# A change to a kernel

A Trainium2 kernel in Tile. Each change is traced through the code before it is run; then its result is given, and at the end why.

## The inputs

The reference program's inputs, by name, type and shape:

~~~text
x: float32 [4, 64, 64, 96]
L0_conv_in_proj_w: float32 [384, 96]
L0_conv_conv_w: float32 [192, 1, 3, 3]
L0_conv_conv_b: float32 [192]
L0_conv_x_proj_weight: float32 [4, 38, 192]
L0_conv_dt_projs_weight: float32 [4, 192, 6]
L0_conv_dt_projs_bias: float32 [4, 192]
L0_conv_A_logs: float32 [768, 16]
L0_conv_Ds: float32 [768]
L0_conv_out_norm_w: float32 [192]
L0_conv_out_norm_b: float32 [192]
L0_conv_out_proj_w: float32 [96, 192]
L1_conv_in_proj_w: float32 [384, 96]
L1_conv_conv_w: float32 [192, 1, 3, 3]
L1_conv_conv_b: float32 [192]
L1_conv_x_proj_weight: float32 [4, 38, 192]
L1_conv_dt_projs_weight: float32 [4, 192, 6]
L1_conv_dt_projs_bias: float32 [4, 192]
L1_conv_A_logs: float32 [768, 16]
L1_conv_Ds: float32 [768]
L1_conv_out_norm_g: float32 [192]
L1_conv_out_norm_b: float32 [192]
L1_conv_out_proj_w: float32 [96, 192]
L2_attn_Wqkv: float32 [96, 288]
L2_attn_bqkv: float32 [288]
L2_attn_Wff: float32 [96, 96]
L2_attn_bff: float32 [96]
L2_ffn_W1: float32 [384, 96]
L2_ffn_b1: float32 [384]
L2_ffn_W2: float32 [96, 384]
L2_ffn_b2: float32 [96]
L3_attn_Wqkv: float32 [96, 288]
L3_attn_bqkv: float32 [288]
L3_attn_Wff: float32 [96, 96]
L3_attn_bff: float32 [96]
L3_ffn_W1: float32 [384, 96]
L3_ffn_b1: float32 [384]
L3_ffn_W2: float32 [96, 384]
L3_ffn_b2: float32 [96]
~~~

## The kernel

This version passes the check below. Parts that the changes do not touch are left out, as marked.

~~~python
from contextlib import ExitStack
import concourse.bass as bass
import concourse.tile as tile
from concourse import mybir
from concourse._compat import with_exitstack
from concourse.masks import make_identity
F32 = mybir.dt.float32
BF16 = mybir.dt.bfloat16
F16 = mybir.dt.float16
E5M2 = mybir.dt.float8e5
AF = mybir.ActivationFunctionType
ALU = mybir.AluOpType
PSUM = bass.MemoryType.PSUM
DRAM = bass.MemoryType.DRAM
NB = 4
HW = 64
L = HW * HW
C = 96
DI = 192
D0 = 128
D1 = DI - D0
NS = 16
R = 6
K = 4
NP = 32 * 3
ND = 2 * 2 * NS
NC = ND + 2 * R
BR = slice(2 * NS, ND)
T = 1024
NG = 2
LAG = 3
OWN, SHARED = "VAVAVAVGVAVAVAVG", "VVVGVAVGVVVGVAVG"
NT = L // 128
HID = 4 * C
EPS = 1e-5
P_CONV, P_CB, P_A, P_DTB, P_D = 0, 9, 10, 10 + K * NS, 14 + K * NS
P_ALL = 18 + K * NS
class InOrder:
    def __init__(self, tc):
        for name in ("tensor", "vector", "scalar", "gpsimd"):
            setattr(self, name, InOrderEngine(tc, getattr(tc.nc, name)))
        self.sync = tc.nc.sync
class InOrderEngine:
    def __init__(self, tc, engine):
        self.tc, self.engine = tc, engine
    def __getattr__(self, op):
        def traced(*args, **kwargs):
            return self.tc.keep_in_program_order(getattr(self.engine, op)(*args, **kwargs))
        return traced
def rstd_of(nc, pool, var, shape, tag, half):
    ve = pool.tile(shape, F32, name=f"{tag}_ve")
    nc.vector.tensor_scalar(ve, var, EPS, None, ALU.add)
    rs = pool.tile(shape, F32, name=f"{tag}_rs")
    nc.gpsimd.tensor_tensor(rs, ve, half, ALU.pow)
    return rs
def scan_layer(tc, cst, ident, half, x_src, x_dst, zg, w):
    nc = tc.nc
    with ExitStack() as layer:
        pw = layer.enter_context(tc.tile_pool(name="s_w", bufs=1))
        pu = layer.enter_context(tc.tile_pool(name="s_u", bufs=1))
        py = layer.enter_context(tc.tile_pool(name="s_y", bufs=2, space=DRAM))
        par = pw.tile([128, 2, P_ALL], F32, name="par")
        nc.sync.dma_start(out=par, in_=w["par"].rearrange("s p c -> p s c"))
        wi = pw.tile([C, 2 * DI], F32, name="wi")
        nc.sync.dma_start(out=wi, in_=w["wi"])
        amat = pw.tile([128, 2, K * NS], F32, name="amat")
        nc.scalar.activation(amat, par[:, :, P_A : P_A + K * NS], AF.Exp)
        nc.vector.tensor_scalar(amat, amat, -1.0, None, ALU.mult)
        dsum = pw.tile([128, 2, 1], F32, name="dsum")
        nc.vector.tensor_reduce(dsum, par[:, :, P_D : P_D + K], mybir.AxisListType.X, ALU.add)
        for pr in range(NB // 2):
            u = [pu.tile([128, L], F32, name=f"u{j}", tag=f"u{j}") for j in range(3)]
            y = py.tile([2, L, DI], F32, name="y")
            scan_inputs(tc, cst, ident, half, x_src, zg, par, wi, pr, u)
            scan_pair(tc, cst, ident, par, amat, dsum, w, u, y)
            scan_outputs(tc, ident, half, x_src, x_dst, zg, w, pr, y)
def scan_inputs(tc, cst, ident, half, x_src, zg, par, wi, pr, u):
    nc = tc.nc
    with ExitStack() as stage:
        pa = stage.enter_context(tc.tile_pool(name="a", bufs=1))
        p2 = stage.enter_context(tc.tile_pool(name="a2", bufs=3))
        pp = stage.enter_context(tc.tile_pool(name="a_ps", bufs=2, space=PSUM))
        diag = pa.tile([128, 2, 9, 128], F32, name="diag")
        for s in range(2):
            for tap in range(9):
                eng = nc.vector if tap % 2 else nc.gpsimd
                eng.tensor_scalar(diag[:, s, tap], ident, par[:, s, P_CONV + tap : P_CONV + tap + 1], None, ALU.mult)
        def padded(name):
            img = pa.tile([128, HW + 2, HW + 2], F32, name=name, tag=name)
            nc.gpsimd.memset(img[:, 0], 0.0)
            nc.gpsimd.memset(img[:, HW + 1], 0.0)
            nc.gpsimd.memset(img[:, 1 : HW + 1, 0:1], 0.0)
            nc.gpsimd.memset(img[:, 1 : HW + 1, HW + 1 : HW + 2], 0.0)
            return img
        def conv(img, s, out):
            for c in range(8):
                ps = pp.tile([128, 8, HW], F32, name="cps", tag="mm", bufs=4)
                for tap in range(9):
                    dy, dx = divmod(tap, 3)
                    nc.tensor.matmul(
                        ps,
                        diag[:, s, tap],
                        img[:, 8 * c + dy : 8 * c + dy + 8, dx : dx + HW],
                        start=(tap == 0),
                        stop=(tap == 8),
                    )
                nc.scalar.activation(
                    out[:, 512 * c : 512 * c + 512],
                    ps.rearrange("p h w -> p (h w)"),
                    AF.Silu,
                    bias=par[:, s, P_CB : P_CB + 1],
                )
        both = padded("img_both")
        for i in range(2):
            b = 2 * pr + i
            xn = pa.tile([C, L], F32, name="xn", tag="xn")
            stats = p2.tile([C, 8, 6], F32, name="stats")
            for g in range(8):
                xt = p2.tile([128, 4, C], F32, name="xt")
                at = b * L + g * 512
                nc.sync.dma_start(out=xt, in_=x_src[at : at + 512, :].rearrange("(j p) c -> p j c", p=128))
                ps = pp.tile([C, 512], F32, name="tps", tag="tp")
                for j in range(4):
                    nc.tensor.transpose(ps[:, 128 * j : 128 * j + 128], xt[:, j], ident)
                nc.scalar.copy(xn[:, 512 * g : 512 * g + 512], ps)
                nc.vector.bn_stats(stats[:, g], ps)
            mv = p2.tile([C, 2], F32, name="mv")
            nc.vector.bn_aggr(mv, stats.rearrange("c g s -> c (g s)"))
            gm = pp.tile([C, 1], F32, name="gm", tag="tp")
            nc.tensor.matmul(gm, cst["group"], mv[:, 0:1], start=True, stop=True)
            mean = p2.tile([C, 1], F32, name="mean")
            nc.vector.tensor_copy(mean, gm)
            dev = p2.tile([C, 1], F32, name="dev")
            nc.vector.tensor_tensor(dev, mv[:, 0:1], mean, ALU.subtract)
            spread = p2.tile([C, 1], F32, name="spread")
            nc.vector.scalar_tensor_tensor(spread, dev, dev, mv[:, 1:2], ALU.mult, ALU.add)
            gv = pp.tile([C, 1], F32, name="gv", tag="tp")
            nc.tensor.matmul(gv, cst["group"], spread, start=True, stop=True)
            rs = rstd_of(nc, p2, gv, [C, 1], "gn", half[:C, 0:1])
            for g in range(4):
                cols = slice(1024 * g, 1024 * g + 1024)
                nc.vector.tensor_scalar(xn[:, cols], xn[:, cols], mean, rs, ALU.subtract, ALU.mult)
            own = padded("img_own")
            for c in range(8):
                rows = slice(1 + 8 * c, 9 + 8 * c)
                ps = pp.tile([128, 8, HW], F32, name="ips", tag="mm", bufs=4)
                nc.tensor.matmul(ps, wi[:, :D0], xn[:, 512 * c : 512 * c + 512], start=True, stop=True)
                nc.vector.tensor_copy(own[:, rows, 1 : HW + 1], ps)
                half_rows = slice(D1 * i, D1 * i + D1)
                ps = pp.tile([128, 8, HW], F32, name="ips", tag="mm", bufs=4)
                nc.tensor.matmul(ps[half_rows], wi[:, D0:DI], xn[:, 512 * c : 512 * c + 512], start=True, stop=True)
                nc.vector.tensor_copy(both[half_rows, rows, 1 : HW + 1], ps[half_rows])
            for g in range(8):
                zs = p2.tile([128, 4, DI], F32, name="zs")
                for h in range(2):
                    ps = pp.tile([128, 2, DI], F32, name="zps", tag="z")
                    for j in range(2):
                        at = 512 * g + 256 * h + 128 * j
                        nc.tensor.matmul(ps[:, j], xn[:, at : at + 128], wi[:, DI:], start=True, stop=True)
                    nc.scalar.activation(zs[:, 2 * h : 2 * h + 2], ps, AF.Silu)
                nc.scalar.dma_start(out=zg[b, g], in_=zs)
            conv(own, 0, u[i])
        conv(both, 1, u[2])
def scan_pair(tc, cst, ident, par, amat, dsum, w, u, y):
    nc = InOrder(tc)
    with ExitStack() as stage:
        pk = stage.enter_context(tc.tile_pool(name="b_k", bufs=2))
        p1 = stage.enter_context(tc.tile_pool(name="b_1", bufs=1))
        p2 = stage.enter_context(tc.tile_pool(name="b_2", bufs=2))
        pm = stage.enter_context(tc.tile_pool(name="b_ps", bufs=1, space=PSUM))
        pd = stage.enter_context(tc.tile_pool(name="b_d", bufs=2, space=DRAM))
        sel = p1.tile([NP, NS, 256], BF16, name="sel")
        nc.sync.dma_start(out=sel, in_=cst["sel"])
        def part(t, tr, c):
            v = t.rearrange("p (h w) -> p w h", w=HW) if tr else t.rearrange("p (h w) -> p h w", w=HW)
            return v[:, 16 * c : 16 * c + 16]
        weights = {}
        def load_weights(k):
            wx = pk.tile([128, 3, NC], F32, name="wx")
            nc.sync.dma_start(out=wx, in_=w["wx"][k])
            wdt = pk.tile([NC, 3, 128], F32, name="wdt")
            nc.sync.dma_start(out=wdt, in_=w["wdt"][k])
            weights[k] = wx, wdt
        def project(k, uv):
            wx = weights[k][0]
            bparts = p2.tile([NP, T], BF16, name="bparts")
            cdt = p2.tile([NC, T], F32, name="cdt")
            crow = pd.tile([ND, T], F32, name="crow")
            bt = p2.tile([128, T // 128, 2 * NS], F32, name="bt")
            projected.append((uv, bparts, crow, cdt, bt))
            for hf, places in enumerate((((0, 6), (0, 8)), ((0, 14), (1, 0)))):
                yield places[0]
                ps = pm.tile([NC, 512], F32, name="xps", tag="m")
# ... lines 194 to 199 left out
            ps = pm.tile([128, T // 128, 2 * NS], F32, name="btps", tag="m")
# ... lines 201 to 204 left out
            rest = p2.tile([ND, T], F32, name="rest", bufs=1)
            mid = p2.tile([ND, T], BF16, name="mid", bufs=1)
# ... lines 207 to 215 left out
        def discretise(k, j, uv, cdt):
            wdt = weights[k][1]
            bias = par[:, j // 2, P_DTB + k : P_DTB + k + 1]
            delta = p2.tile([128, T], F32, name="delta")
            du = p2.tile([128, T], F32, name="du")
            dut = p2.tile([128, T // 128, 128], F32, name="dut")
            made.append((delta, du, dut))
            yield 2
            ps = pm.tile([128, T], F32, name="dps", tag="m")
# ... lines 225 to 234 left out
            ps = pm.tile([128, T // 128, 128], F32, name="dups", tag="m")
# ... lines 236 to 239 left out
            yield None
        def spread(to, crow, j, row):
            for i in range(2) if j == 2 else (j,):
                half = to[D1 * i : D1 * i + D1] if j == 2 else to
                at = row + NS * i
                nc.sync.dma_start(out=half, in_=crow[at : at + to.shape[1]].partition_broadcast(D1 if j == 2 else 128))
        steps = [(k, ci, j) for k in range(K) for ci in range(L // T) for j in range(3)]
        projected, made = [], []
        def chunk_of(k, ci):
            return k % 2 == 1, L // T - 1 - ci if k >= 2 else ci
        def begin_project(k, ci):
            tr, c = chunk_of(k, ci)
            return project(k, [part(t, tr, c) for t in u])
        def begin_discretise(at):
            k, _, j = steps[at]
            uv, _, _, cdt, _ = projected[at // 3]
            return discretise(k, j, uv, cdt)
        def drive(pieces, place):
            while pieces and pieces[0] == place:
                pieces[0] = next(pieces[1])
        groups = [(at, n) for at in range(len(steps)) for n in range(0, NS, NG)]
        of = (0, 128, 64)
        def maker(g, i):
            at, n0 = groups[g]
            return (SHARED if steps[at][2] == 2 else OWN)[n0 + i]
        def exp_of(out, g, i):
            at, n0 = groups[g]
            k, _, j = steps[at]
            col = k * NS + n0 + i
            nc.scalar.activation(out, made[at][0], AF.Exp, scale=amat[:, j // 2, col : col + 1])
        def start_ahead(g):
            at, n0 = groups[g]
            das, xs = {}, {}
            for i in range(NG):
                if maker(g, i) == "A":
                    xs[i] = outer(g, i)
                if maker(g, i) != "G":
                    das[i] = p2.tile([128, T], F32, name="da", bufs=4)
                    exp_of(das[i], g, i)
            return das, xs
        def outer(g, i):
            at, n0 = groups[g]
            j = steps[at][2]
            dut, bt = made[at][2], projected[at // 3][4]
            x = p2.tile([128, T // 128, 128], F32, name="x")
            for t in range(T // 128):
                for im, cols in ((0, slice(0, D1)), (1, slice(D1, 128))) if j == 2 else ((j, slice(0, 128)),):
                    col = NS * im + n0 + i
                    nc.scalar.mul(x[:, t, cols], dut[:, t, cols], bt[:, t, col : col + 1])
            return x
        def start_cb(g):
            at, n0 = groups[g]
            cb = p2.tile([128, NG, T], F32, name="cb")
            spread(cb, projected[at // 3][2], steps[at][2], n0)
            return cb
        bbs = {}
        def start_bb(g):
            at, n0 = groups[g]
            for i in range(NG):
                if maker(g, i) == "G":
                    bbs[g, i] = p2.tile([128, 1, T], F32, name="bb", bufs=1)
                    spread(bbs[g, i], projected[at // 3][2], steps[at][2], 2 * NS + n0 + i)
        def start_dbu(g):
            out = {}
            for i in range(NG):
                if (g, i) in bbs:
                    out[i] = p2.tile([128, T], F32, name="dbu", bufs=1)
                    nc.gpsimd.tensor_tensor(out[i], made[groups[g][0]][1], bbs.pop((g, i))[:, 0], ALU.mult)
            return out
        def start_bp(g, i, xs):
            at, n0 = groups[g]
            _, _, j = steps[at]
            bp = pm.tile([128, T], F32, name="bp", bufs=2)
# ... lines 313 to 328 left out
        sums, kept = {}, {}
        def add_up(g, i, h):
            at, n0 = groups[g]
            n = n0 + i
            if n == 0:
                sums[at] = yp = pm.tile([128, T // 128, 128], F32, name="yp")
                if at in skips:
                    onto_time(yp, skips.pop(at), True, False)
                else:
                    before = kept.pop(at)
                    for t in range(0, T // 128, 4):
                        nc.tensor.matmul(yp[:, t : t + 4], ident, before[:, t : t + 4], start=True, stop=False)
            onto_time(sums[at], h[:, i], False, n == NS - 1)
        def onto_time(yp, v, first, final):
            for t in range(T // 128):
                nc.tensor.matmul(
                    yp[:, t],
                    v[:, 128 * t : 128 * t + 128],
                    ident,
                    start=first and t % 4 == 0,
                    stop=final and t % 4 == 3,
                    is_transpose=True,
                )
        skips = {}
        def start_skip(at):
            k, _, j = steps[at]
            if k == 0:
                skips[at] = p2.tile([128, T], F32, name="skip", bufs=1)
                nc.scalar.mul(
                    skips[at].rearrange("p (a b) -> p a b", b=HW), projected[at // 3][0][j], dsum[:, j // 2]
                )
        def places(at, tile_):
            k, ci, j = steps[at]
            tr, c = chunk_of(k, ci)
            for i in range(2) if j == 2 else (j,):
                to, cols = (slice(D0, DI), slice(D1 * i, D1 * i + D1)) if j == 2 else (slice(0, D0), slice(0, D0))
                if tr:
                    v = y[i].rearrange("(h w) d -> h w d", w=HW)
                    for a in range(2):
                        yield tile_[HW * a : HW * a + HW, :, cols], v[:, 16 * c + a : 16 * c + 16 : 2, to]
                else:
                    v = y[i, T * c : T * c + T, to]
                    yield tile_[:, :, cols], v.rearrange("(t p) d -> p t d", p=128)
        def load_kept(at):
            if steps[at][0]:
                kept[at] = p2.tile([128, T // 128, 128], F32, name="kept", bufs=1)
                for tile_, there in places(at, kept[at]):
                    nc.sync.dma_start(out=tile_, in_=there)
        def finish_sum(at):
            tile_ = p2.tile([128, T // 128, 128], F32, name="ysum", bufs=1)
            nc.scalar.copy(tile_, sums.pop(at))
            for tile_, there in places(at, tile_):
                nc.sync.dma_start(out=there, in_=tile_)
        load_weights(0)
        for _ in begin_project(0, 0):
            pass
        for _ in begin_discretise(0):
# ... lines 386 to 390 left out
        def sum_of(g):
            for i in range(NG):
                add_up(g, i, hs[g])
            del hs[g]
        def begun(pieces):
            return [next(pieces), pieces]
        for g, (at, n0) in enumerate(groups):
            k, ci, j = steps[at]
            rev, first, final = k >= 2, ci == 0, ci == L // T - 1
            if n0 == 0:
                if first and j == 0:
                    last = [pk.tile([128, NS], F32, name=f"last{i}", tag=f"last{i}") for i in range(3)]
# ... lines 403 to 419 left out
            hs[g] = h = p2.tile([128, NG, T], F32, name="h", bufs=LAG + 1)
            du = made[at][1]
            for i in range(NG):
                if maker(g, i) == "V":
                    nc.vector.tensor_tensor(bps[i], du, bps[i], ALU.mult)
            way = slice(None, None, -1) if rev else slice(None)
            for i in range(NG):
                nc.vector.tensor_tensor_scan(
                    h[:, i, way],
                    (da[i] if i in da else bps[i])[:, way],
                    (bps[i] if i in da else dbu[i])[:, way],
                    0.0 if first else last[j][:, n0 + i : n0 + i + 1],
                    ALU.mult,
                    ALU.add,
                )
            drive(discretising, n0)
            if n0 == NG * (LAG - 1) and at > 0:
                finish_sum(at - 1)
            drive(projecting, (j, n0))
            if not final:
                nc.gpsimd.tensor_copy(last[j][:, n0 : n0 + NG], h[:, :, 0] if rev else h[:, :, T - 1])
            for i in range(NG):
                nc.gpsimd.tensor_tensor(h[:, i], h[:, i], cb[:, i], ALU.mult)
        for g in range(len(groups) - LAG, len(groups)):
            sum_of(g)
        finish_sum(len(steps) - 1)
def scan_outputs(tc, ident, half, x_src, x_dst, zg, w, pr, y):
    nc = tc.nc
    with ExitStack() as stage:
        pc = stage.enter_context(tc.tile_pool(name="c", bufs=1))
        p2 = stage.enter_context(tc.tile_pool(name="c2", bufs=3))
        pp = stage.enter_context(tc.tile_pool(name="c_ps", bufs=2, space=PSUM))
        wo = pc.tile([C, 2, C], F32, name="wo")
        nc.sync.dma_start(out=wo, in_=w["wo"])
        norm = pc.tile([128, 2, DI], F32, name="norm")
        nc.sync.dma_start(out=norm, in_=w["norm"].partition_broadcast(128))
        for g in range(NT // 2):
            zs = p2.tile([128, 2, 2, DI], F32, name="zs")
            xr = p2.tile([128, 2, 2, C], F32, name="xr")
            for i in range(2):
                b = 2 * pr + i
                nc.sync.dma_start(out=zs[:, :, i], in_=zg[b, g // 2, :, 2 * (g % 2) : 2 * (g % 2) + 2])
                at = b * L + 256 * g
                nc.sync.dma_start(out=xr[:, :, i], in_=x_src[at : at + 256, :].rearrange("(t p) c -> p t c", p=128))
            ys = p2.tile([128, 2, 2, DI], F32, name="ys")
            for i in range(2):
                at = 256 * g
                nc.sync.dma_start(out=ys[:, :, i], in_=y[i, at : at + 256].rearrange("(t p) d -> p t d", p=128))
            stats = p2.tile([128, 2, 2, 6], F32, name="ystats")
            mv = p2.tile([128, 2, 2, 2], F32, name="ymv")
            for t in range(2):
                for i in range(2):
                    nc.vector.bn_stats(stats[:, t, i], ys[:, t, i])
                    nc.vector.bn_aggr(mv[:, t, i], stats[:, t, i])
            rs = rstd_of(nc, p2, mv[:, :, :, 1], [128, 2, 2], "ln", half[:, 0:4].rearrange("p (t i) -> p t i", i=2))
            yn = p2.tile([128, 2, 2, DI], F32, name="yn")
            for t in range(2):
                for i in range(2):
                    nc.vector.tensor_scalar(
                        yn[:, t, i], ys[:, t, i], mv[:, t, i, 0:1], rs[:, t, i : i + 1], ALU.subtract, ALU.mult
                    )
            ynf = yn.rearrange("p t i d -> p (t i) d")
            for e, eng in ((0, nc.vector), (1, nc.gpsimd)):
                row = norm[:, e : e + 1].to_broadcast([128, 4, DI])
                eng.tensor_tensor(ynf, ynf, row, ALU.add if e else ALU.mult)
            nc.gpsimd.tensor_tensor(yn, yn, zs, ALU.mult)
            po = pp.tile([128, 2, 2, C], F32, name="po")
            for t in range(2):
                pt = pp.tile([C, 2, 2, 128], F32, name="pt")
                for i in range(2):
                    for q in range(2):
                        nc.tensor.transpose(pt[:, i, q], yn[:, t, i, C * q : C * q + C], ident)
                gt = p2.tile([C, 2, 2, 128], F32, name="gt")
                nc.scalar.copy(gt, pt)
                for i in range(2):
                    for q in range(2):
                        nc.tensor.matmul(po[:, t, i], gt[:, i, q], wo[:, q], start=(q == 0), stop=(q == 1))
            xo = p2.tile([128, 2, 2, C], F32, name="xo")
            nc.vector.tensor_tensor(xo, xr, po, ALU.add)
            for i in range(2):
                at = (2 * pr + i) * L + 256 * g
                nc.gpsimd.dma_start(out=x_dst[at : at + 256, :].rearrange("(t p) c -> p t c", p=128), in_=xo[:, :, i])
def token_norm(nc, pool, pp, ident, half, t, out):
    stats = pool.tile([128, NT, 6], F32, name="tstats")
    mv = pool.tile([128, NT, 2], F32, name="tmv")
    for j in range(NT):
        nc.vector.bn_stats(stats[:, j], t[:, j])
        nc.vector.bn_aggr(mv[:, j], stats[:, j])
    rs = rstd_of(nc, pool, mv[:, :, 1], [128, NT], "tn", half)
    tn = pool.tile([128, NT, C], F32, name="tn")
    for j in range(NT):
        eng = nc.gpsimd if j % 4 == 3 else nc.vector
        eng.tensor_scalar(tn[:, j], t[:, j], mv[:, j, 0:1], rs[:, j : j + 1], ALU.subtract, ALU.mult)
    for g in range(NT // 4):
        ps = pp.tile([C, 512], F32, name="tnps", tag="tp")
        for j in range(4):
            nc.tensor.transpose(ps[:, 128 * j : 128 * j + 128], tn[:, 4 * g + j], ident)
        nc.scalar.activation(out[:C, 512 * g : 512 * g + 512], ps, AF.Copy, saturate=False)
def attention(tc, cst, ident, half, tok, w):
    nc = tc.nc
    with ExitStack() as stage:
        p1 = stage.enter_context(tc.tile_pool(name="t1", bufs=1))
        p2 = stage.enter_context(tc.tile_pool(name="t2", bufs=2))
        pp = stage.enter_context(tc.tile_pool(name="t_ps", bufs=2, space=PSUM))
        wqkv = p1.tile([C + 1, 3 * C], F32, name="wqkv")
        nc.sync.dma_start(out=wqkv[:C], in_=w["Wqkv"])
        nc.sync.dma_start(out=wqkv[C : C + 1], in_=w["bqkv"].unsqueeze(0))
        wff = p1.tile([C, C], F32, name="wff")
        nc.sync.dma_start(out=wff, in_=w["Wff"])
        for b in range(NB):
            t = tok[b]
            tnt = p2.tile([C + 1, L], F32, name="tnt")
            nc.gpsimd.memset(tnt[C : C + 1], 1.0)
            token_norm(nc, p2, pp, ident, half, t, tnt)
            qt = p2.tile([C + 1, L], F32, name="qt")
            nc.gpsimd.memset(qt[C : C + 1], 1.0)
            for c in range(L // 512):
                cols = slice(512 * c, 512 * c + 512)
                ps = pp.tile([C, 512], F32, name="qps", tag="mm")
                nc.tensor.matmul(ps, wqkv[:, :C], tnt[:, cols], start=True, stop=True)
                nc.scalar.copy(qt[:C, cols], ps)
            vk = pp.tile([C, C], F32, name="vk", tag="vk", bufs=1)
            for g in range(NT // 2):
                ps = pp.tile([128, 2, 2 * C], F32, name="kvps", tag="mm")
# ... lines 544 to 546 left out
                kv = p2.tile([128, 2, 2 * C], F32, name="kv", bufs=3)
# ... lines 548 to 556 left out
            heads = p2.tile([C, C], F32, name="heads")
            nc.vector.tensor_tensor(heads, cst["heads"], vk, ALU.mult)
            ps = pp.tile([C, C], F32, name="wps", tag="vk", bufs=1)
            nc.tensor.matmul(ps, heads, wff, start=True, stop=True)
            wq = p2.tile([C + 1, C], F32, name="wq")
            nc.sync.dma_start(out=wq[C : C + 1], in_=w["bff"].unsqueeze(0))
            nc.vector.tensor_copy(wq[:C], ps)
            for g in range(NT // 4):
                po = pp.tile([128, 4, C], F32, name="ops", tag="o")
# ... lines 566 to 570 left out
def ffn(tc, ident, half, tok, w, out=None):
    nc = tc.nc
    NH = HID // 128
    with ExitStack() as stage:
        p1 = stage.enter_context(tc.tile_pool(name="f1", bufs=1))
        p2 = stage.enter_context(tc.tile_pool(name="f2", bufs=2))
        pp = stage.enter_context(tc.tile_pool(name="f_ps", bufs=2, space=PSUM))
        def quantised(shape, src, name, back=False):
            raw = p1.tile(shape, F32, name=name)
            nc.sync.dma_start(out=raw, in_=src)
            q = p1.tile(shape, E5M2, name=name + "q")
            nc.vector.tensor_copy(q, raw, saturate=False)
            if back:
                nc.vector.tensor_copy(raw, q)
                return raw
            return q
# ... lines 587 to 590 left out
        for b in range(NB):
            t = tok[b]
            xq = p2.tile([C, L], E5M2, name="xq")
            token_norm(nc, p2, pp, ident, half, t, xq)
            for c in range(L // 512):
                cols = slice(512 * c, 512 * c + 512)
                hq = p2.tile([128, NH, 512], E5M2, name="hq")
                for k in range(NH):
                    ps = pp.tile([128, 512], F32, name="hps", tag="mm", bufs=3)
                    nc.tensor.matmul(ps, w1[:, 128 * k : 128 * k + 128], xq[:, cols], start=True, stop=True)
                    h = p2.tile([128, 512], F16, name="h16")
                    nc.scalar.copy(h, ps)
                    hb = p2.tile([128, 512], F16, name="hb16")
                    nc.vector.tensor_scalar(hb, h, b1[:, k : k + 1], 0.0, ALU.add, ALU.max)
                    nc.gpsimd.tensor_copy(hq[:, k], hb, saturate=False)
                po = pp.tile([128, 4, C], F32, name="ops", tag="o")
                for j in range(4):
                    for k in range(NH):
                        nc.tensor.matmul(
                            po[:, j], hq[:, k, 128 * j : 128 * j + 128], w2[:, k], start=(k == 0), stop=(k == NH - 1)
                        )
                o = p2.tile([128, 4, C], F16, name="o16")
                nc.scalar.copy(o, po)
                ob = p2.tile([128, 4, C], F16, name="ob16")
                nc.vector.tensor_tensor(ob, o, b2.to_broadcast([128, 4, C]), ALU.add)
                tg = t[:, 4 * c : 4 * c + 4]
                nc.vector.tensor_tensor(tg, tg, ob, ALU.add)
            if out is not None:
                nc.sync.dma_start(out=out[b * L : (b + 1) * L, :].rearrange("(p j) c -> p j c", j=NT), in_=t)
@with_exitstack
def hybrid_kernel(ctx: ExitStack, tc: tile.TileContext, a):
    nc = tc.nc
    cpool = ctx.enter_context(tc.tile_pool(name="const", bufs=1))
    dram = ctx.enter_context(tc.tile_pool(name="dram", bufs=1, space=DRAM))
    ident = cpool.tile([128, 128], F32, name="ident")
    make_identity(nc, ident)
    half = cpool.tile([128, NT], F32, name="half")
    nc.vector.memset(half, -0.5)
    cst = {"sel": a["c_sel"]}
    for name in ("group", "heads"):
        cst[name] = cpool.tile([C, C], F32, name=name)
        nc.sync.dma_start(out=cst[name], in_=a[f"c_{name}"])
    x = a["x"]
    for n in range(2):
        x_next = dram.tile([NB * L, C], F32, name=f"x{n + 1}")
        zg = dram.tile([NB, 8, 128, 4, DI], F32, name=f"zg{n}")
        w = {k: a[f"l{n}_{k}"] for k in ("par", "wi", "wx", "wdt", "norm", "wo")}
        scan_layer(tc, cst, ident, half, x, x_next, zg, w)
        x = x_next
    ptok = ctx.enter_context(tc.tile_pool(name="tok", bufs=1))
    tok = []
    for b in range(NB):
        tok.append(ptok.tile([128, NT, C], F32, name=f"tok{b}"))
        nc.sync.dma_start(out=tok[b], in_=x[b * L : (b + 1) * L, :].rearrange("(p j) c -> p j c", j=NT))
    for n in (2, 3):
        attention(tc, cst, ident, half, tok, {k: a[f"l{n}_{k}"] for k in ("Wqkv", "bqkv", "Wff", "bff")})
        ffn(tc, ident, half, tok, {k: a[f"l{n}_{k}"] for k in ("W1", "b1", "W2", "b2")}, a["out"] if n == 3 else None)
def constants():
    import ml_dtypes
    import numpy as np
    sel = np.zeros((3, 2, NS, NS, 2, 128), ml_dtypes.bfloat16)
    for n in range(NS):
        for i in range(2):
            sel[:, i, n, n, i] = 1
    at = np.arange(C)
    group = np.where(at[:, None] // 3 == at[None] // 3, np.float32(1) / np.float32(3), np.float32(0))
    heads = np.where(at[:, None] // 16 == at[None] // 16, np.float32(0.25), np.float32(0))
    return {
        "c_sel": sel.reshape(NP, NS, 256),
        "c_group": group.astype(np.float32),
        "c_heads": heads.astype(np.float32),
    }
def scan_weights(inputs, n, norm):
    import numpy as np
    def get(name):
        return np.asarray(inputs[f"L{n}_conv_{name}"])
    def rows(v):
        return np.stack([v[:D0], np.concatenate([v[D0:], v[D0:]])])
    def per_direction(v):
        return np.moveaxis(v.reshape(K, DI, -1), 0, 1).reshape(DI, -1)
    par = np.concatenate(
        [
            get("conv_w").reshape(DI, 9),
            get("conv_b").reshape(DI, 1),
            per_direction(get("A_logs")),
            per_direction(get("dt_projs_bias")),
            per_direction(get("Ds")),
        ],
        axis=1,
    )
    xp = np.swapaxes(get("x_proj_weight"), 1, 2)
    dt = np.swapaxes(get("dt_projs_weight"), 1, 2)
    wx = np.zeros((K, 128, 3, NC), np.float32)
    wdt = np.zeros((K, NC, 3, 128), np.float32)
    for i in range(2):
        at = slice(D1 * i, D1 * i + D1)
        ranks = slice(ND + R * i, ND + R * i + R)
        for tile_, to, of in ((i, slice(0, D0), slice(0, D0)), (2, at, slice(D0, DI))):
            for s, cols in ((0, slice(R + NS, None)), (1, slice(R, R + NS))):
                col = 2 * NS * s + NS * i
                wx[:, to, tile_, col : col + NS] = xp[:, of, cols]
            col = ND + R * i
            wx[:, to, tile_, col : col + R] = xp[:, of, :R]
            wdt[:, ranks, tile_, to] = dt[:, :, of]
    return {
        f"l{n}_par": rows(par),
        f"l{n}_wi": get("in_proj_w").T,
        f"l{n}_wx": wx,
        f"l{n}_wdt": wdt,
        f"l{n}_norm": np.stack([get(norm), get("out_norm_b")]),
        f"l{n}_wo": np.moveaxis(get("out_proj_w").T.reshape(2, C, C), 0, 1),
    }
def kernel_arrays(inputs):
    import numpy as np
    arrays = {"x": np.asarray(inputs["x"]).reshape(NB * L, C), **constants()}
    arrays |= scan_weights(inputs, 0, "out_norm_w") | scan_weights(inputs, 1, "out_norm_g")
    for n in (2, 3):
        for name in ("Wqkv", "bqkv", "Wff", "bff"):
            arrays[f"l{n}_{name}"] = np.asarray(inputs[f"L{n}_attn_{name}"])
        arrays[f"l{n}_W1"] = np.asarray(inputs[f"L{n}_ffn_W1"]).T
        arrays[f"l{n}_b1"] = np.asarray(inputs[f"L{n}_ffn_b1"]).reshape(HID // 128, 128).T
        arrays[f"l{n}_W2"] = np.asarray(inputs[f"L{n}_ffn_W2"]).T
        arrays[f"l{n}_b2"] = np.asarray(inputs[f"L{n}_ffn_b2"])
    return {name: np.ascontiguousarray(v) for name, v in arrays.items()}
def kernel(**inputs):
    import concourse.bacc as bacc
    from concourse.bass_utils import run_bass_kernel_spmd
    nc = bacc.Bacc("TRN2", target_bir_lowering=False, num_devices=1)
    arrays, args = {}, {}
    for name, v in kernel_arrays(inputs).items():
        arrays[f"in_{name}"] = v
        args[name] = nc.dram_tensor(f"in_{name}", v.shape, mybir.dt.from_np(v.dtype), kind="ExternalInput").ap()
    args["out"] = nc.dram_tensor("out_0", (NB * L, C), F32, kind="ExternalOutput").ap()
    with tile.TileContext(nc) as tc:
        hybrid_kernel(tc, args)
    r = run_bass_kernel_spmd(nc, [arrays], core_ids=[0])
    return r.results[0]["out_0"].reshape(NB, HW, HW, C)
~~~

## The check

Each version is built for the chip and then run in the instruction-level simulator with its race detector on. The run must end, and the outputs must be finite and agree with the reference within bounds. A version can fail by a data race, a semaphore race, a deadlock, NaN or inf, wrong values, a read of memory that it has not written, or a refusal by the build. The simulator fills memory that was never written with NaN and refuses most reads of bytes that still belong to an earlier tile. Tile gives a tile its slot at its first write; tiles of one tag take their slots in the order in which the code first writes them, while other ready work may be reordered; a deadlock over slots is found when the kernel is built. The race detector takes semaphore waits and drains, with what follows from them, as order. Queue order serves between TensorE's matmuls and transposes, except in the row-tile case below; on another engine it does not order a compute instruction's write after an earlier compute instruction's read, whatever the distance. It also counts as data races, when nothing orders them, two engines on one PSUM bank and 32-partition quadrant, reads included; two matmuls from different row tiles of one tiling mode into one bank and quadrant; and two Pool instructions in which different Q7 cores both read or both write the same 16 partitions, the cores being counted from each operand's start partition. A wait on an engine's compute instruction covers its earlier compute instructions. Most reads of SBUF or PSUM bytes last written under another tensor's name are refused, padding included.

## Change 1, to the kernel above

~~~diff
--- before.py
+++ after.py
@@ -34,7 +34,8 @@
 HID = 4 * C
 EPS = 1e-5
 P_CONV, P_CB, P_A, P_DTB, P_D = 0, 9, 10, 10 + K * NS, 14 + K * NS
-P_ALL = 18 + K * NS
+P_NW, P_NB = 18 + K * NS, 19 + K * NS
+P_ALL = 20 + K * NS
 class InOrder:
     def __init__(self, tc):
         for name in ("tensor", "vector", "scalar", "gpsimd"):
@@ -61,8 +62,11 @@
         py = layer.enter_context(tc.tile_pool(name="s_y", bufs=2, space=DRAM))
         par = pw.tile([128, 2, P_ALL], F32, name="par")
         nc.sync.dma_start(out=par, in_=w["par"].rearrange("s p c -> p s c"))
-        wi = pw.tile([C, 2 * DI], F32, name="wi")
-        nc.sync.dma_start(out=wi, in_=w["wi"])
+        wi = pw.tile([C, 2, 2 * DI], F32, name="wi")
+        nc.sync.dma_start(out=wi, in_=w["wi"].rearrange("i c d -> c i d"))
+        diag = pw.tile([128, 9, 128], F32, name="diag")
+        for tap in range(9):
+            nc.vector.tensor_scalar(diag[:, tap], ident, par[:, 0, P_CONV + tap : P_CONV + tap + 1], None, ALU.mult)
         amat = pw.tile([128, 2, K * NS], F32, name="amat")
         nc.scalar.activation(amat, par[:, :, P_A : P_A + K * NS], AF.Exp)
         nc.vector.tensor_scalar(amat, amat, -1.0, None, ALU.mult)
@@ -71,49 +75,58 @@
         for pr in range(NB // 2):
             u = [pu.tile([128, L], F32, name=f"u{j}", tag=f"u{j}") for j in range(3)]
             y = py.tile([2, L, DI], F32, name="y")
-            scan_inputs(tc, cst, ident, half, x_src, zg, par, wi, pr, u)
+            scan_inputs(tc, cst, ident, half, x_src, zg[pr], par, wi, diag, pr, u)
             scan_pair(tc, cst, ident, par, amat, dsum, w, u, y)
-            scan_outputs(tc, ident, half, x_src, x_dst, zg, w, pr, y)
-def scan_inputs(tc, cst, ident, half, x_src, zg, par, wi, pr, u):
+            scan_outputs(tc, ident, half, x_src, x_dst, zg[pr], par, w, pr, y)
+def scan_inputs(tc, cst, ident, half, x_src, zg, par, wi, diag, pr, u):
     nc = tc.nc
     with ExitStack() as stage:
         pa = stage.enter_context(tc.tile_pool(name="a", bufs=1))
         p2 = stage.enter_context(tc.tile_pool(name="a2", bufs=3))
         pp = stage.enter_context(tc.tile_pool(name="a_ps", bufs=2, space=PSUM))
-        diag = pa.tile([128, 2, 9, 128], F32, name="diag")
-        for s in range(2):
-            for tap in range(9):
-                eng = nc.vector if tap % 2 else nc.gpsimd
-                eng.tensor_scalar(diag[:, s, tap], ident, par[:, s, P_CONV + tap : P_CONV + tap + 1], None, ALU.mult)
-        def padded(name):
-            img = pa.tile([128, HW + 2, HW + 2], F32, name=name, tag=name)
-            nc.gpsimd.memset(img[:, 0], 0.0)
-            nc.gpsimd.memset(img[:, HW + 1], 0.0)
+        imgs = []
+        for j in range(3):
+            img = pa.tile([128, HW + 2, HW + 2], F32, name=f"img{j}", tag=f"img{j}")
+            nc.vector.memset(img[:, 0], 0.0)
+            nc.vector.memset(img[:, HW + 1], 0.0)
             nc.gpsimd.memset(img[:, 1 : HW + 1, 0:1], 0.0)
             nc.gpsimd.memset(img[:, 1 : HW + 1, HW + 1 : HW + 2], 0.0)
-            return img
-        def conv(img, s, out):
-            for c in range(8):
-                ps = pp.tile([128, 8, HW], F32, name="cps", tag="mm", bufs=4)
-                for tap in range(9):
-                    dy, dx = divmod(tap, 3)
-                    nc.tensor.matmul(
-                        ps,
-                        diag[:, s, tap],
-                        img[:, 8 * c + dy : 8 * c + dy + 8, dx : dx + HW],
-                        start=(tap == 0),
-                        stop=(tap == 8),
-                    )
-                nc.scalar.activation(
-                    out[:, 512 * c : 512 * c + 512],
-                    ps.rearrange("p h w -> p (h w)"),
-                    AF.Silu,
-                    bias=par[:, s, P_CB : P_CB + 1],
+            imgs.append(img)
+        def silu_of(j, c, n, src, bias):
+            cols = slice(HW * c, HW * (c + n))
+            nc.scalar.activation(u[j][:, cols], u[j][:, cols] if src is None else src, AF.Silu, bias=bias)
+        def taps():
+            return [(tap, *divmod(tap, 3)) for tap in range(9)]
+        def conv_product(j, c):
+            ps = pp.tile([128, 8, HW], F32, name="cps", tag="mm", bufs=5)
+            for tap, dy, dx in taps():
+                rows = slice(c + dy, c + dy + 8)
+                nc.tensor.matmul(
+                    ps, diag[:, tap], imgs[j][:, rows, dx : dx + HW], start=(tap == 0), stop=(tap == 8)
                 )
-        both = padded("img_both")
+            bias = par[:, j // 2, P_CB : P_CB + 1]
+            silu_of(j, c, 8, ps.rearrange("p h w -> p (h w)"), bias)
+        def conv_chain(j, c, n, split):
+            s = j // 2
+            to = u[j].rearrange("p (h w) -> p h w", w=HW)[:, c : c + n]
+            bias = par[:, s, P_CB : P_CB + 1]
+            for tap, dy, dx in taps():
+                v = imgs[j][:, c + dy : c + dy + n, dx : dx + HW]
+                weight = par[:, s, P_CONV + tap : P_CONV + tap + 1]
+                if tap == 0 and split:
+                    nc.scalar.activation(to, v, AF.Identity, bias=bias, scale=weight)
+                elif tap == 0:
+                    nc.vector.tensor_scalar(to, v, weight, bias, ALU.mult, ALU.add)
+                elif split:
+                    term = p2.tile([128, n, HW], F32, name="term")
+                    nc.scalar.mul(term, v, weight)
+                    nc.gpsimd.tensor_tensor(to, to, term, ALU.add)
+                else:
+                    nc.vector.scalar_tensor_tensor(to, v, weight, to, ALU.mult, ALU.add)
+            silu_of(j, c, n, None, 0.0)
         for i in range(2):
             b = 2 * pr + i
-            xn = pa.tile([C, L], F32, name="xn", tag="xn")
+            xn = pa.tile([C, L], F32, name="xn", tag=f"xn{i}")
             stats = p2.tile([C, 8, 6], F32, name="stats")
             for g in range(8):
                 xt = p2.tile([128, 4, C], F32, name="xt")
@@ -137,30 +150,34 @@
             gv = pp.tile([C, 1], F32, name="gv", tag="tp")
             nc.tensor.matmul(gv, cst["group"], spread, start=True, stop=True)
             rs = rstd_of(nc, p2, gv, [C, 1], "gn", half[:C, 0:1])
-            for g in range(4):
-                cols = slice(1024 * g, 1024 * g + 1024)
+            mine, other = slice(D1 * i, D1 * i + D1), slice(D1 - D1 * i, 128 - D1 * i)
+            for c in range(8):
+                cols = slice(512 * c, 512 * c + 512)
                 nc.vector.tensor_scalar(xn[:, cols], xn[:, cols], mean, rs, ALU.subtract, ALU.mult)
-            own = padded("img_own")
-            for c in range(8):
                 rows = slice(1 + 8 * c, 9 + 8 * c)
-                ps = pp.tile([128, 8, HW], F32, name="ips", tag="mm", bufs=4)
-                nc.tensor.matmul(ps, wi[:, :D0], xn[:, 512 * c : 512 * c + 512], start=True, stop=True)
-                nc.vector.tensor_copy(own[:, rows, 1 : HW + 1], ps)
-                half_rows = slice(D1 * i, D1 * i + D1)
-                ps = pp.tile([128, 8, HW], F32, name="ips", tag="mm", bufs=4)
-                nc.tensor.matmul(ps[half_rows], wi[:, D0:DI], xn[:, 512 * c : 512 * c + 512], start=True, stop=True)
-                nc.vector.tensor_copy(both[half_rows, rows, 1 : HW + 1], ps[half_rows])
-            for g in range(8):
-                zs = p2.tile([128, 4, DI], F32, name="zs")
-                for h in range(2):
-                    ps = pp.tile([128, 2, DI], F32, name="zps", tag="z")
-                    for j in range(2):
-                        at = 512 * g + 256 * h + 128 * j
-                        nc.tensor.matmul(ps[:, j], xn[:, at : at + 128], wi[:, DI:], start=True, stop=True)
-                    nc.scalar.activation(zs[:, 2 * h : 2 * h + 2], ps, AF.Silu)
-                nc.scalar.dma_start(out=zg[b, g], in_=zs)
-            conv(own, 0, u[i])
-        conv(both, 1, u[2])
+                pss = []
+                for q in range(3):
+                    ps = pp.tile([128, 8, HW], F32, name=f"ips{q}", tag="mm", bufs=5)
+                    nc.tensor.matmul(ps, wi[:, i, 128 * q : 128 * q + 128], xn[:, cols], start=True, stop=True)
+                    pss.append(ps)
+                nc.scalar.copy(imgs[i][:, rows, 1 : HW + 1], pss[0])
+                nc.scalar.copy(imgs[2][mine, rows, 1 : HW + 1], pss[1][mine])
+                zs = p2.tile([128, 2, 512], F32, name="zs")
+                flat = [ps.rearrange("p h w -> p (h w)") for ps in pss]
+                nc.scalar.activation(zs[other, 0], flat[1][other], AF.Silu)
+                nc.scalar.activation(zs[:, 1], flat[2], AF.Silu)
+                nc.sync.dma_start(out=zg[i, :, cols], in_=zs[:, 1])
+                nc.sync.dma_start(out=zg[2, mine, cols], in_=zs[other, 0])
+            if i == 0:
+                for c in range(0, 48, 16):
+                    conv_chain(0, c, 16, False)
+                conv_chain(0, 48, 16, True)
+        for c in range(0, 48, 8):
+            conv_product(1, c)
+        conv_chain(1, 48, 16, True)
+        for c in range(0, 48, 16):
+            conv_chain(2, c, 16, False)
+        conv_chain(2, 48, 16, True)
 def scan_pair(tc, cst, ident, par, amat, dsum, w, u, y):
     nc = InOrder(tc)
     with ExitStack() as stage:
@@ -443,62 +460,76 @@
         for g in range(len(groups) - LAG, len(groups)):
             sum_of(g)
         finish_sum(len(steps) - 1)
-def scan_outputs(tc, ident, half, x_src, x_dst, zg, w, pr, y):
+def scan_outputs(tc, ident, half, x_src, x_dst, zg, par, w, pr, y):
     nc = tc.nc
     with ExitStack() as stage:
         pc = stage.enter_context(tc.tile_pool(name="c", bufs=1))
-        p2 = stage.enter_context(tc.tile_pool(name="c2", bufs=3))
+        p2 = stage.enter_context(tc.tile_pool(name="c2", bufs=4))
         pp = stage.enter_context(tc.tile_pool(name="c_ps", bufs=2, space=PSUM))
-        wo = pc.tile([C, 2, C], F32, name="wo")
-        nc.sync.dma_start(out=wo, in_=w["wo"])
-        norm = pc.tile([128, 2, DI], F32, name="norm")
-        nc.sync.dma_start(out=norm, in_=w["norm"].partition_broadcast(128))
+        wo = pc.tile([128, 2, C], F32, name="wo")
+        nc.sync.dma_start(out=wo, in_=w["wo"].rearrange("s p c -> p s c"))
         for g in range(NT // 2):
-            zs = p2.tile([128, 2, 2, DI], F32, name="zs")
+            at = 256 * g
+            zt = p2.tile([128, 3, 256], F32, name="zt")
+            nc.sync.dma_start(out=zt, in_=zg[:, :, at : at + 256].rearrange("j p t -> p j t"))
             xr = p2.tile([128, 2, 2, C], F32, name="xr")
+            ys = p2.tile([128, 2, 3 * 128], F32, name="ys")
+            for i, to, of in (
+                (0, slice(0, DI), slice(0, DI)),
+                (1, slice(DI, 256), slice(D0, DI)),
+                (1, slice(256, 384), slice(0, D0)),
+            ):
+                nc.sync.dma_start(
+                    out=ys[:, :, to], in_=y[i, at : at + 256, of].rearrange("(t p) d -> p t d", p=128)
+                )
             for i in range(2):
-                b = 2 * pr + i
-                nc.sync.dma_start(out=zs[:, :, i], in_=zg[b, g // 2, :, 2 * (g % 2) : 2 * (g % 2) + 2])
-                at = b * L + 256 * g
-                nc.sync.dma_start(out=xr[:, :, i], in_=x_src[at : at + 256, :].rearrange("(t p) c -> p t c", p=128))
-            ys = p2.tile([128, 2, 2, DI], F32, name="ys")
-            for i in range(2):
-                at = 256 * g
-                nc.sync.dma_start(out=ys[:, :, i], in_=y[i, at : at + 256].rearrange("(t p) d -> p t d", p=128))
+                there = (2 * pr + i) * L + at
+                nc.sync.dma_start(
+                    out=xr[:, :, i], in_=x_src[there : there + 256, :].rearrange("(t p) c -> p t c", p=128)
+                )
             stats = p2.tile([128, 2, 2, 6], F32, name="ystats")
             mv = p2.tile([128, 2, 2, 2], F32, name="ymv")
             for t in range(2):
                 for i in range(2):
-                    nc.vector.bn_stats(stats[:, t, i], ys[:, t, i])
+                    nc.vector.bn_stats(stats[:, t, i], ys[:, t, DI * i : DI * i + DI])
                     nc.vector.bn_aggr(mv[:, t, i], stats[:, t, i])
             rs = rstd_of(nc, p2, mv[:, :, :, 1], [128, 2, 2], "ln", half[:, 0:4].rearrange("p (t i) -> p t i", i=2))
-            yn = p2.tile([128, 2, 2, DI], F32, name="yn")
+            shift = p2.tile([128, 2, 2], F32, name="shift")
+            nc.vector.scalar_tensor_tensor(shift, mv[:, :, :, 0], -1.0, rs, ALU.mult, ALU.mult)
+            yn = p2.tile([128, 2, 3 * 128], F32, name="yn")
             for t in range(2):
                 for i in range(2):
-                    nc.vector.tensor_scalar(
-                        yn[:, t, i], ys[:, t, i], mv[:, t, i, 0:1], rs[:, t, i : i + 1], ALU.subtract, ALU.mult
+                    cols = slice(DI * i, DI * i + DI)
+                    nc.scalar.activation(
+                        yn[:, t, cols], ys[:, t, cols], AF.Identity, bias=shift[:, t, i : i + 1], scale=rs[:, t, i : i + 1]
                     )
-            ynf = yn.rearrange("p t i d -> p (t i) d")
-            for e, eng in ((0, nc.vector), (1, nc.gpsimd)):
-                row = norm[:, e : e + 1].to_broadcast([128, 4, DI])
-                eng.tensor_tensor(ynf, ynf, row, ALU.add if e else ALU.mult)
-            nc.gpsimd.tensor_tensor(yn, yn, zs, ALU.mult)
+            pt = pp.tile([128, 3, 2, 128], F32, name="pt")
+            for j, first in enumerate((0, 256, 128)):
+                for t in range(2):
+                    nc.tensor.transpose(pt[:, j, t], yn[:, t, first : first + 128], ident)
+            gt = p2.tile([128, 3, 2, 128], F32, name="gt")
+            for s, js in ((0, slice(0, 2)), (1, slice(2, 3))):
+                nc.scalar.activation(
+                    gt[:, js],
+                    pt[:, js],
+                    AF.Identity,
+                    bias=par[:, s, P_NB : P_NB + 1],
+                    scale=par[:, s, P_NW : P_NW + 1],
+                )
+            nc.vector.tensor_tensor(gt, gt, zt.rearrange("p j (t q) -> p j t q", q=128), ALU.mult)
             po = pp.tile([128, 2, 2, C], F32, name="po")
             for t in range(2):
-                pt = pp.tile([C, 2, 2, 128], F32, name="pt")
                 for i in range(2):
-                    for q in range(2):
-                        nc.tensor.transpose(pt[:, i, q], yn[:, t, i, C * q : C * q + C], ident)
-                gt = p2.tile([C, 2, 2, 128], F32, name="gt")
-                nc.scalar.copy(gt, pt)
-                for i in range(2):
-                    for q in range(2):
-                        nc.tensor.matmul(po[:, t, i], gt[:, i, q], wo[:, q], start=(q == 0), stop=(q == 1))
+                    mine = slice(D1 * i, D1 * i + D1)
+                    nc.tensor.matmul(po[:, t, i], gt[:, i, t], wo[:, 0], start=True, stop=False)
+                    nc.tensor.matmul(po[:, t, i], gt[mine, 2, t], wo[mine, 1], start=False, stop=True)
             xo = p2.tile([128, 2, 2, C], F32, name="xo")
             nc.vector.tensor_tensor(xo, xr, po, ALU.add)
             for i in range(2):
-                at = (2 * pr + i) * L + 256 * g
-                nc.gpsimd.dma_start(out=x_dst[at : at + 256, :].rearrange("(t p) c -> p t c", p=128), in_=xo[:, :, i])
+                there = (2 * pr + i) * L + at
+                nc.sync.dma_start(
+                    out=x_dst[there : there + 256, :].rearrange("(t p) c -> p t c", p=128), in_=xo[:, :, i]
+                )
 def token_norm(nc, pool, pp, ident, half, t, out):
     stats = pool.tile([128, NT, 6], F32, name="tstats")
     mv = pool.tile([128, NT, 2], F32, name="tmv")
@@ -633,8 +664,8 @@
     x = a["x"]
     for n in range(2):
         x_next = dram.tile([NB * L, C], F32, name=f"x{n + 1}")
-        zg = dram.tile([NB, 8, 128, 4, DI], F32, name=f"zg{n}")
-        w = {k: a[f"l{n}_{k}"] for k in ("par", "wi", "wx", "wdt", "norm", "wo")}
+        zg = [dram.tile([3, 128, L], F32, name=f"zg{n}{pr}") for pr in range(NB // 2)]
+        w = {k: a[f"l{n}_{k}"] for k in ("par", "wi", "wx", "wdt", "wo")}
         scan_layer(tc, cst, ident, half, x, x_next, zg, w)
         x = x_next
     ptok = ctx.enter_context(tc.tile_pool(name="tok", bufs=1))
@@ -675,6 +706,8 @@
             per_direction(get("A_logs")),
             per_direction(get("dt_projs_bias")),
             per_direction(get("Ds")),
+            get(norm).reshape(DI, 1),
+            get("out_norm_b").reshape(DI, 1),
         ],
         axis=1,
     )
@@ -692,13 +725,15 @@
             col = ND + R * i
             wx[:, to, tile_, col : col + R] = xp[:, of, :R]
             wdt[:, ranks, tile_, to] = dt[:, :, of]
+    wi = get("in_proj_w").T
+    own, last, gate, gate_last = np.split(wi, (D0, DI, DI + D0), axis=1)
+    wi = np.stack([np.concatenate(v, axis=1) for v in ((own, last, gate_last, gate), (own, gate_last, last, gate))])
     return {
         f"l{n}_par": rows(par),
-        f"l{n}_wi": get("in_proj_w").T,
+        f"l{n}_wi": wi,
         f"l{n}_wx": wx,
         f"l{n}_wdt": wdt,
-        f"l{n}_norm": np.stack([get(norm), get("out_norm_b")]),
-        f"l{n}_wo": np.moveaxis(get("out_proj_w").T.reshape(2, C, C), 0, 1),
+        f"l{n}_wo": rows(get("out_proj_w").T),
     }
 def kernel_arrays(inputs):
     import numpy as np
~~~

### Trace

1. Hunks in order.
- Constants: `P_NW`=82, `P_NB`=83, `P_ALL`=84.
- `scan_layer`: `wi` becomes [96,2,384]; `diag` [128,9,128] moves to `s_w`, s=0 only; `zg[pr]` is passed on.
- `scan_inputs`: three images live at once (`img0..2`); `conv_product` (PE, tag `mm`, bufs 5); `conv_chain` (DVE, or ACT plus Pool with `term`); `xn` gets tags `xn0`, `xn1`; three projections per chunk; gate `zs` [128,2,512] goes to `zg` [3,128,L].
- `scan_outputs`: `c2` bufs 4; `wo` [128,2,96]; `zt`, `ys`, `yn`, `shift`; PSUM `pt` [128,3,2,128]; two matmuls per `po[:, t, i]`; store moves to the sync queue.
- `hybrid_kernel`: `zg` list. Host: two `par` columns, permuted `wi`, `wo` by `rows`.

2. SBUF per partition in `scan_inputs`. `s_u`: 3×16384=49152. `s_w`: par 672, wi 3072, diag 4608, amat 512, dsum small, about 8900. `a`: 3×66×66×4=52272 plus 2×16384=32768. `a2`, bufs 3: xt 4608, zs 12288, term 16×64×4×3=12288, small tiles about 1500. `const`: 512+128+768. Total about 175 KB, below about 208 KiB. Fits.

3. SBUF in `scan_pair`. `s_w` stays live: wi grows 1536 bytes, diag adds 4608, par 16; 6160 more. Printed tiles, in KiB: u 48; sel 8; wx 2×912 B and wdt 2×1536 B, 4.8; bparts 4; cdt 8; bt 2; rest 4; mid 2; delta, du, dut 24; da 16; x 8; cb 16; bb, dbu, skip, kept, ysum 20; h 4×8=32; last 0.4. Sum 197.2. Add `s_w` 8.7 and const 1.4: 207.3. That is near 208, so in bytes: 49152+8192+1824+3072+4096+8192+2048+4096+2048+24576+16384+8192+16384+20480+32768+384=201888; `s_w` 672+3072+4608+512+32=8896; const 1408. Total 212192 against about 212,800: about 600 bytes spare. Lines of project, discretise and start_bp are left out; any tile there is not counted. The usable size is stated only as approximate, and padding per tile can add a little. The printed total fits narrowly; this stays an open risk of refusal.

4. PSUM banks. `a_ps`: `tp` 2 banks, `mm` 5, `z` gone: 7 of 8. Three `mm` tiles are live per chunk, released by the ACT reads that follow; 5 slots give no cycle. `c_ps`: `pt` is 768 fp32=3072 B, 2 banks ×2=4; `po` 384 fp32, 1 bank ×2=2; 6 of 8. Each transpose writes 512 B at offset 512·(2j+t), never across a bank. The read `pt[:, 0:2]` is exactly bank 0, `pt[:, 2:3]` bank 1.

5. Projection layout. For i=0, columns are own 0:128, last 128:192, gate_last 192:256, gate 256:384. `np.split` at (128,192,320) gives widths 128, 64, 128, 64. `mine`=0:64, `other`=64:128: `pss[1][mine]` is last, `[other]` is gate_last. For i=1, `mine`=64:128, `other`=slice(0,64), order own, gate_last, last: consistent. `zg[2, mine, cols]` takes `zs[other, 0]`, the only half written; `zs[:, 1]` is whole. The unwritten half is never read. Over i=0,1 and c=0..7, `zg[0]`, `zg[1]` and both halves of `zg[2]` are filled for all 4096 columns. Both readers of `pss[1]` are on ACT, so there is no two-engine bank pair.

6. Images. Rows 0 and 65 and columns 0 and 65 are set by memsets; interior rows 1..64 by `nc.scalar.copy`; `imgs[2]` gets both halves before `conv_chain(2, …)`. For c=48, n=16, dy=2, rows 50:66 reach row 65, in bounds. `conv_product(1, 40)` reads rows up to 50. Coverage of `u`: j=0 rows 0..47 and 48..63; j=1 rows 0..47 by product, 48..63 by chain; j=2 likewise complete. `diag` uses s=0 and j=1 gives `j // 2`=0: right weights.

7. Chains. Tap 0 writes `to`=v·w+bias with two fp32 pointer scalars, or ACT Identity with scale and bias pointers. Later taps add in place; all DVE inputs start at partition 0. Pool reads only SBUF, full 128 partitions, each core its own 16. `silu_of(..., None, 0.0)` adds no second bias. `term` is written before Pool reads it, and Tile holds its three slots. Values match the convolution.

8. Output layout. `ys` columns: 0:192 image 0; 192:256 image 1 channels 128:192; 256:384 image 1 channels 0:128. The statistics over `DI*i : DI*i+DI` do not depend on order. `shift`=-mean·rs, so `yn` is normalised. Transposes with first=(0,256,128): j=0 image 0 own, j=1 image 1 own, j=2 both last halves, partitions 0:64 and 64:128. This matches `zg`, and `rows` duplicates the last 64 channels for `par[:,1]` and `wo[:,1]`. Norm weight and bias come per partition with s=0 for j<2 and s=1 for j=2. `zt` is ordered (t q) like `gt`. The arithmetic is right.

9. `po` matmuls. All four groups share one bank, all 128 output partitions. Order on PE: A0 (K=128, start), B0 `gt[0:64, 2, 0]`, A1, B1 `gt[64:128, 2, 0]`, A2, B2 rows 0:64, A3, B3 rows 64:128. Does a start clear an open group? Each group closes before the next `start=True`, which clears bits and not data, so sums are right in order.

10. Do row tiles collide? B0 runs on row tile 0 and B1 on row tile 64, both K=64, M=128: one tiling mode, different row tiles, same bank and all four quadrants. The Trainium skill, PSUM page, states that different row tiles may not write one bank at the same time and that software must synchronise them. Between B0 and B1 stands only A1, on the same PE queue. Tile gives two TensorE instructions queue order only, and the check says queue order does not serve across row tiles. Does any wait lie between? A1 waits on `gt[:, 1, 0]` and B1 on `gt`, both written by the DVE multiply issued before A0, so nothing there follows from B0's completion. `po` is one tile for both i, and `xo` reads it only after B3. No semaphore or drain orders B0 against B1. The detector counts this pair as a race, at g=0, t=0 of the first `scan_outputs`.

11. Remaining places. `x_dst` stores on the sync queue hit disjoint rows of a DRAM pool tile tracked by Tile; `zg` tiles have distinct names. `scan_pair` code is unchanged apart from the space left to it.

12. Weighing. A space refusal (step 3) would come first, but the printed total fits by about 600 bytes, so it is only possible. The row-tile pair `gt[mine, 2, t]`, `wo[mine, 1]` into one `po` bank is present on every schedule, with no line ordering it. The forecast is a data race on the `po` bank in the first `scan_outputs`.

Verdict before the run: it fails with a data race (chance of passing: 15 in 100).

### Result

The version failed with a data race.

~~~text
PsumBankConflict: PSUM bank conflict (core 0): PE WRITE(po_20077) and the earlier PE WRITE(po_20077) both use PSUM bank 4, partitions 0-31, and nothing orders them: the earlier instruction is PE instruction #10651 and engine PE is only synchronized with PE instructions through #10648. PSUM collision: two Tensor Engine matmuls from different row tiles (stationary operands at SBUF partitions 0 and 64, tiling mode 64x128) write the same PSUM bank quadrant (partitions 0-127 and 0-127) without ordering. The PE array runs different row tiles of one tiling mode concurrently; on trn2 this is NRT error 1004 (PSUM_COLLISION) at 4 or more fp32 columns per matmul and silently wrong sums at 1-2 columns.
Prior Instruction I-20079 :  PE Matmult out=[dt.float32@po_20077_set:[[384, 128], [1, 96]]] in=[dt.float32@wo_20034_set+96:[[192, 64], [1, 96]], dt.float32@gt_20073_set+512:[[768, 64], [1, 128]]] start_tensor_calc=False stop_tensor_calc=True tile_size=(64, 128) tile_position=(0, 0) 
Current Instruction I-20081 :  PE Matmult out=[dt.float32@po_20077_set+96:[[384, 128], [1, 96]]] in=[dt.float32@wo_20034_set+12384:[[192, 64], [1, 96]], dt.float32@gt_20073_set+49664:[[768, 64], [1, 128]]] start_tensor_calc=False stop_tensor_calc=True tile_size=(64, 128) tile_position=(64, 0) 
~~~

## Trying a fix

Step 10 found this fault. Its B0 is I-20079 at tile_position (0, 0), its B1 is I-20081 at (64, 0); both write po_20077 in bank 4, the second at offset 96. A PSUM tile per image leaves each bank only one 64x128 row tile.

~~~diff
--- before.py
+++ after.py
@@ -518,12 +518,13 @@
                 )
             nc.vector.tensor_tensor(gt, gt, zt.rearrange("p j (t q) -> p j t q", q=128), ALU.mult)
-            po = pp.tile([128, 2, 2, C], F32, name="po")
+            po = [pp.tile([128, 2, C], F32, name=f"po{i}", tag=f"po{i}") for i in range(2)]
             for t in range(2):
                 for i in range(2):
                     mine = slice(D1 * i, D1 * i + D1)
-                    nc.tensor.matmul(po[:, t, i], gt[:, i, t], wo[:, 0], start=True, stop=False)
-                    nc.tensor.matmul(po[:, t, i], gt[mine, 2, t], wo[mine, 1], start=False, stop=True)
+                    nc.tensor.matmul(po[i][:, t], gt[:, i, t], wo[:, 0], start=True, stop=False)
+                    nc.tensor.matmul(po[i][:, t], gt[mine, 2, t], wo[mine, 1], start=False, stop=True)
             xo = p2.tile([128, 2, 2, C], F32, name="xo")
-            nc.vector.tensor_tensor(xo, xr, po, ALU.add)
+            for i in range(2):
+                nc.vector.tensor_tensor(xo[:, :, i], xr[:, :, i], po[i], ALU.add)
             for i in range(2):
                 there = (2 * pr + i) * L + at
~~~

The tags keep row tiles 0 and 64 in separate slots in every round. PSUM becomes pt 2 banks × 2 plus po0 and po1 one bank × 2 each: exactly 8 of 8. Each group still closes before the next start in its bank, and the two vector adds cover all of xo. The build's space is already proven apart from this PSUM count. What remains is a fault later in the run or wrong values, which the first stop could have hidden. Chance of passing: 88 in 100.

The patched version passed the check.

The run confirms that separate `po0` and `po1` tiles end the race, that 8 of 8 banks build, and that the outputs agree in the simulator; the patched version was not run on a chip. The patch cures the fault and adds no wait between the row tiles. It gives up two spare PSUM banks and the single wide add into `xo`, and keeps the 64-row matmuls.

## Why change 1 failed

The deciding rule comes from the Trainium skill's PSUM page: different row tiles may not access one bank at the same time, and software must synchronise them. The original kernel's `gt[:, i, q]` always started at partition 0, so its matmuls used one row tile and queue order was enough.

Overlap would harm a chip; whether the intervening 128-row matmul keeps the pair apart there was not run.

The trace in hindsight. Step 10 decided it, with the real cause and the pair the message names (t=0, rows 0 and 64). Its "g=0" and "first `scan_outputs`" are likely; the message names neither.

Step 6 has one false count: "`conv_product(1, 40)` reads rows up to 50". With dy=2 the slice is 42:50, so the last row read is 49.

Step 3's sum recounts to 212192 bytes, about 600 spare, but it did not count tiles in the left-out lines of project, discretise and start_bp, and it was held against an approximate limit. The build accepted it, which settles that doubt; the patched version leaves `scan_pair` space alone. Step 4's 6 of 8 banks for `c_ps` held for the failing version and became 8 of 8 in the patched version. The pass supports the layouts of steps 5 to 8 in the simulator only, step 8's duplicated `wo[:, 1]` included. The trace named no second fault, and the run showed none.

To carry over. When a change slices matmul operands to different partition ranges, such as 0:64 and 64:128, check whether those matmuls write the same PSUM bank and quadrant with no wait or drain to order them, since TensorE queue order does not separate different row tiles of one tiling mode. A PSUM tile of its own for each row tile keeps them in different banks, if the banks suffice.
